# A change to a kernel

A Trainium2 kernel in raw Bass. Each change is traced through the code before it is run; then its result is given, and at the end why.

## The inputs

From the reference program:

~~~python
kernel_name = 'mk_macaron_d1_jaxref_r4_074989'
_drawn_inputs = setup_inputs
def setup_inputs(seed: int=0):
    np.random.seed(seed)
    _w = jnp.asarray
    def _L0_attn_setup():
        import jax, jax.numpy as jnp
        import numpy as np
        B, S, D, H = (4, 512, 256, 16)
        DH = D // H
        key = jax.random.key(seed)
        ks = jax.random.split(key, 9)
        sc = 0.02
        return {'x': jax.random.normal(ks[0], (B, S, D), jnp.float32), 'WQ': jax.random.normal(ks[1], (D, D), jnp.float32) * sc, 'bQ': jax.random.normal(ks[2], (D,), jnp.float32) * sc, 'WK': jax.random.normal(ks[3], (D, D), jnp.float32) * sc, 'bK': jax.random.normal(ks[4], (D,), jnp.float32) * sc, 'WV': jax.random.normal(ks[5], (D, D), jnp.float32) * sc, 'bV': jax.random.normal(ks[6], (D,), jnp.float32) * sc, 'WO': jax.random.normal(ks[7], (DH, D), jnp.float32) * sc, 'bO': jax.random.normal(ks[8], (D,), jnp.float32) * sc}
    _L0_attn_in = _L0_attn_setup()
    def _L0_ffn_setup():
        import jax, jax.numpy as jnp
        import numpy as np
        N_EXPERTS = 16
        TOP_K = 4
        HIDDEN = 256
        INTER = 128
        B, S = (2, 256)
        key = jax.random.key(seed)
        k1, k2, k3, k4, k5 = jax.random.split(key, 5)
        return {'hidden_states': jax.random.normal(k1, (B, S, HIDDEN), dtype=jnp.float32), 'gate_w': jax.random.normal(k2, (N_EXPERTS, HIDDEN), dtype=jnp.float32) * 0.02, 'w1': jax.random.normal(k3, (N_EXPERTS, HIDDEN, INTER), dtype=jnp.float32) * 0.02, 'w3': jax.random.normal(k4, (N_EXPERTS, HIDDEN, INTER), dtype=jnp.float32) * 0.02, 'w2': jax.random.normal(k5, (N_EXPERTS, INTER, HIDDEN), dtype=jnp.float32) * 0.02}
    _L0_ffn_in = _L0_ffn_setup()
    _d = {'L0_attn_x': _L0_attn_in['x'], 'L0_attn_WQ': _L0_attn_in['WQ'], 'L0_attn_bQ': _L0_attn_in['bQ'], 'L0_attn_WK': _L0_attn_in['WK'], 'L0_attn_bK': _L0_attn_in['bK'], 'L0_attn_WV': _L0_attn_in['WV'], 'L0_attn_bV': _L0_attn_in['bV'], 'L0_attn_WO': _L0_attn_in['WO'], 'L0_attn_bO': _L0_attn_in['bO'], 'L0_ffn_gate_w': _L0_ffn_in['gate_w'], 'L0_ffn_w1': _L0_ffn_in['w1'], 'L0_ffn_w3': _L0_ffn_in['w3'], 'L0_ffn_w2': _L0_ffn_in['w2']}
    _x0 = _d['L0_attn_x']
    _d['L0_attn_x'] = jax.random.normal(jax.random.fold_in(jax.random.key(seed), 1), (4, 1024, 256), dtype=_x0.dtype)
    del _x0
    return _d
def setup_inputs(seed=0):
    import zlib
    import numpy as np
    out = dict(_drawn_inputs(seed))
    spreads = {}
    factors = {'L0_attn_WQ': 8.0,
     'L0_attn_bQ': 8.0,
     'L0_attn_WK': 8.0,
     'L0_attn_bK': 8.0,
     'L0_attn_WV': 6.879,
     'L0_attn_bV': 8.0,
     'L0_attn_WO': 5.379,
     'L0_ffn_gate_w': 8.0,
     'L0_ffn_w1': 8.0,
     'L0_ffn_w3': 8.0,
     'L0_ffn_w2': 8.0}
    for name, (base, spread) in spreads.items():
        noise = np.random.default_rng([zlib.crc32(name.encode()), seed]).standard_normal(out[name].shape)
        drawn = base * np.exp(spread * noise) if base else spread * noise
        out[name] = jnp.asarray(drawn.astype(out[name].dtype))
    for name, factor in factors.items():
        out[name] = (out[name] * factor).astype(out[name].dtype)
    return out
~~~

## The kernel

This version passes the check below. Parts that the changes do not touch are left out, as marked.

~~~python
from contextlib import ExitStack
import concourse.bass as bass
from concourse import mybir
F32 = mybir.dt.float32
F32R = mybir.dt.float32r
BF16 = mybir.dt.bfloat16
U32 = mybir.dt.uint32
I32 = mybir.dt.int32
ALU = mybir.AluOpType
ACT = mybir.ActivationFunctionType
AX = mybir.AxisListType
P = 128
B, S, D = 4, 1024, 256
TOKENS = B * S
TILES = TOKENS // P
KT = D // P
CHUNK_TILES = 4
CHUNK = CHUNK_TILES * P
CHUNKS = TOKENS // CHUNK
E, TOP_K, INTER = 16, 4, 128
# ... lines 21 to 24 left out
BLOCKS = TILES // BT
# ... lines 26 to 36 left out
H, DH = 16, 16
QUAD = 4
QUADS = H // QUAD
QT = S // P
HALF = 512
EPS = 1e-5
NEG = -1.0e30
Q_PART = [0, 0, 1, 0, 2, 1]
K_PART = [0, 1, 0, 2, 0, 1]
SROWS = DH * len(Q_PART)
MROWS = 2
class Steps:
    def __init__(self, eng, sem):
        self.eng, self.sem, self.n, self.base = eng, sem, 0, 0
    def then(self, ins, alone=False):
        ins.then_inc(self.sem, 1)
        self.n += 1
        self.eng.wait_ge(self.sem, self.base + self.n)
        if alone:
            self.eng.sem_inc(self.sem, 1)
            self.n += 1
class Norm:
    def __init__(self, nc, ctx, name):
        def sb(n, shape, dt):
            return ctx.enter_context(nc.sbuf_tensor(f"{name}_{n}", shape, dt, side="right"))
        def sem(n):
            return ctx.enter_context(nc.semaphore(f"{name}_{n}"))
# ... lines 64 to 75 left out
        self.turned = ctx.enter_context(nc.psum_tensor(f"{name}_turned", [P, 2, HALF], F32))
# ... lines 77 to 84 left out
    def vector_stats(self, dve, steps, x_res, c, tiles):
        for j in tiles:
            ins = dve.bn_stats(self.stats[:, j, :], x_res[:, bass.ds(c * CHUNK_TILES + j, 1), :])
        if CHUNK_TILES - 1 not in tiles:
            return
        steps.then(ins, alone=True)
# ... lines 91 to 93 left out
        dve.tensor_scalar(self.veps[:, :], self.mv[:, :, 1], EPS, None, ALU.add).then_inc(self.veps_ready, 1)
# ... lines 95 to 100 left out
    def vector_rstd(self, dve, steps, k, taken):
# ... lines 102 to 104 left out
        steps.then(dve.tensor_scalar(self.fix[:, :], self.fix[:, :], -0.5, 1.5, ALU.mult, ALU.add))
# ... lines 106 to 109 left out
        dve.sem_inc(self.rstd_ready, 1)
    def scalar_apply(self, act, x_res, k, static):
        act.wait_ge(self.rstd_ready, k + 1)
        for j in range(CHUNK_TILES):
            act.activation(self.xn[:, j, :].rearrange("p (a d) -> p a d", a=1),
                           x_res[:, bass.ds(k * CHUNK_TILES + j, 1), :], ACT.Identity,
                           bias=self.nmr[:, j:j + 1], scale=self.rstd[:, j:j + 1]).then_inc(self.xn_ready, 1)
    def tensor_turn(self, pe, ident, j, k):
        pe.wait_ge(self.xn_ready, k * CHUNK_TILES + j + 1)
        pe.wait_ge(self.xt_ready, k * CHUNK_TILES + j + 1)
        for h in range(KT):
            ins = pe.transpose(self.turned[:, j % 2, h * P:(h + 1) * P], self.xn[:, j, h * P:(h + 1) * P], ident[:, :])
        ins.then_inc(self.turned_ready, 1)
    def scalar_start(self, act):
        act.sem_inc(self.xt_ready, 2)
# ... lines 125 to 137 left out
def three_passes(pe, out, a_hi, a_lo, b_hi, b_lo, first, last):
    pe.matmul(out, a_hi, b_hi, start=first, stop=False)
# ... lines 140 to 143 left out
def ffn(nc, name, nth, scattered, row_gathered, gate_t, x_in, x_res, ident, before_b, ones_b, gate_w, w1, w3, w2, xs_dram, ys_dram, out):
    with ExitStack() as ctx:
        def sb(n, shape, dt):
            return ctx.enter_context(nc.sbuf_tensor(f"{name}_{n}", shape, dt))
        def ps(n, shape):
            return ctx.enter_context(nc.psum_tensor(f"{name}_{n}", shape, F32))
        def sem(n):
            return ctx.enter_context(nc.semaphore(f"{name}_{n}"))
# ... lines 152 to 155 left out
        half = KT * CHUNK
        tail_cut = sb("tail_cut", [P, 2, half], F32R)
# ... lines 158 to 189 left out
        base = sb("base", [P, E, BT], F32)
        row = sb("row", [P, BT, E], F32)
        row8 = sb("row8", [P, BT, 8], F32)
        index = sb("index", [P, BLOCKS, BT, TOP_K], U32)
# ... lines 194 to 205 left out
        with ExitStack() as head:
            w_stage = head.enter_context(nc.sbuf_tensor(f"{name}_w_stage", [P, STAGES, WGROUP, KT, 2, INTER], F32))
            head_cut = head.enter_context(nc.sbuf_tensor(f"{name}_head_cut", [P, 2, half], F32R))
# ... lines 209 to 211 left out
        f_ps = ps("f_ps", [P, HALF])
        xt_ps = ps("xt_ps", [P, 2, HALF])
        gu_ps = ps("gu_ps", [P, 2, 2, GU])
        at_ps = ps("at_ps", [P, HALF])
# ... lines 216 to 283 left out
        def _(sp):
# ... lines 285 to 294 left out
            def load_x(c):
                x_view = x_in.rearrange("b (j p) d -> b p j d", p=P)
                sp.dma_start(x_res[:, c * BT:(c + 1) * BT, :], x_view[c]).then_inc(x_loaded[c], 16)
            def clear(i):
                if i == 0:
                    sp.wait_ge(zero_ready, 1)
                at = xs_dram[i].rearrange("(p q) d -> p (q d)", p=P)
                zero = y[:, :, :, :].rearrange("p r j d -> p (r j d)")
                for c in range(0, ROWS // P * D, Y_RING * 2 * D):
                    sp.dma_start(at[:, c:c + Y_RING * 2 * D], zero).then_inc(xs_zeroed[i], 16)
# ... lines 305 to 346 left out
            if out is not None:
                out_view = out.rearrange("b (j p) d -> b p j d", p=P)
                def store_out(b, first):
                    js = slice(first, first + CHUNK_TILES)
                    sp.dma_start(out_view[b][:, js, :], x_res[:, b * BT + js.start:b * BT + js.stop, :]).then_inc(stored, 16)
                sp.wait_ge(o_added, 2 * E)
                store_out(0, 0)
                for b in range(1, BLOCKS):
                    for first in range(0, BT, CHUNK_TILES):
                        sp.wait_ge(combined, TOP_K * ((b - 1) * BT + first + CHUNK_TILES))
                        store_out(b, first)
# ... lines 358 to 361 left out
        def _(pool):
# ... lines 363 to 374 left out
            def scatter(b):
# ... lines 376 to 380 left out
                for i in range(BT):
                    if i == ROOT_AT.get(b):
                        square_root(b + 1)
                    for k in range(TOP_K):
                        pool.indirect_dma_start(xs_dram[(b + 1) % 2], bass.IndirectOffsetOnAxis(index[:, b, i, k:k + 1], 0),
                                                xn[:, b % 2, i, :], None, bounds_check=ROWS - 1,
                                                oob_is_err=False).then_inc(scattered[b], 16)
            def gather(b):
# ... lines 389 to 391 left out
                for i in range(BT):
# ... lines 393 to 395 left out
                    for k in range(TOP_K):
                        pool.indirect_dma_start(gathered[:, t % G_RING, k, :], None, ys_dram[b],
                                                bass.IndirectOffsetOnAxis(index[:, b, i, k:k + 1], 0),
# ... lines 399 to 414 left out
        def _(act):
# ... lines 416 to 420 left out
            def normalize(b, i):
# ... lines 422 to 427 left out
                act.activation(xn[:, b % 2, i, :], x_res[:, b * BT + i, :], ACT.Identity, bias=nmr[:, b % 2, i:i + 1],
                               scale=rstd[:, b % 2, i:i + 1]).then_inc(xn_ready, 1)
# ... lines 430 to 526 left out
        def _(dve):
# ... lines 528 to 536 left out
            def early_stats(b):
                if x_in is not None:
                    dve.wait_ge(x_loaded[b], 16)
                for i in range(BT // 2):
                    dve.bn_stats(stats[:, i, :], x_res[:, b * BT + i, :])
            def late_stats(b):
                for i in range(BT // 2, BT):
                    ins = dve.bn_stats(stats[:, i, :], x_res[:, b * BT + i, :])
# ... lines 545 to 548 left out
                dve.tensor_scalar(veps[:, :], mv[:, :, 1], EPS, None, ALU.add).then_inc(veps_ready, 1)
            def inverse_root(b):
# ... lines 551 to 553 left out
                steps.then(dve.tensor_scalar(fix[:, :], fix[:, :], -0.5, 1.5, ALU.mult, ALU.add))
# ... lines 555 to 575 left out
            def compare(b):
# ... lines 577 to 579 left out
                steps.then(dve.tensor_reduce(n_above[:, :], above[:, :, :], AX.X, ALU.add))
            def choose(b):
                for i in range(BT):
                    ins = dve.tensor_tensor_scan(place[:, i, :], ones[:, 0:E], equal[:, i, :], n_above[:, i:i + 1],
                                                 ALU.mult, ALU.add)
# ... lines 585 to 589 left out
                dve.tensor_tensor(chosen[:, :, :], above[:, :, :], equal[:, :, :], ALU.add).then_inc(chosen_ready, 1)
            def weigh(b):
# ... lines 592 to 594 left out
                steps.then(dve.tensor_reduce(total[:, :], expo[:, :, :], AX.X, ALU.add))
# ... lines 596 to 600 left out
            def count(b):
# ... lines 602 to 604 left out
                steps.then(dve.tensor_tensor_scan(flat[:, 1:E * BT + 1], ones[:, :], counts[:, :, :].rearrange("p e i -> p (e i)"),
                                                  0.0, ALU.mult, ALU.add))
# ... lines 607 to 611 left out
                steps.then(dve.tensor_reduce(n_tiles[:, :], over[:, :, :], AX.X, ALU.add))
                steps.then(dve.tensor_tensor_scan(tile_ends[:, 1:E + 1], ones[:, 0:E], n_tiles[:, :], 0.0, ALU.mult, ALU.add))
            def place_rows(b):
                steps.then(dve.scalar_tensor_tensor(shift[:, :], tile_ends[:, 0:E], float(P), counted[:, 0:E, 0],
                                                    ALU.mult, ALU.subtract))
                steps.then(dve.tensor_tensor(base[:, :, :], counted[:, 0:E, :],
                                             shift[:, :].rearrange("p (e a) -> p e a", a=1).broadcast_to([P, E, BT]), ALU.add))
                dve.scalar_tensor_tensor(row[:, :, :], f_ps[:, 0:P].rearrange("p (i e) -> p i e", e=E), 1.0,
                                         base[:, :, :].rearrange("p e i -> p i e"), ALU.add, ALU.add).then_inc(prefix_taken, 1)
# ... lines 621 to 625 left out
                dve.tensor_scalar(index[:, b, :, :], row8[:, :, 0:TOP_K], 1.0, None, ALU.subtract).then_inc(index_ready, 1)
            def place_experts(b):
# ... lines 628 to 630 left out
                steps.then(dve.tensor_reduce(expert_f[:, :], passed[:, :, :], AX.X, ALU.add))
                dve.tensor_scalar(expert_of[:, b % 2, :], expert_f[:, :], float(E - 1), None, ALU.min).then_inc(expert_ready, 1)
            def place_scores(b):
# ... lines 634 to 639 left out
                steps.then(dve.tensor_reduce(weight[:, b, :, :], same[:, :, :, :], AX.X, ALU.add))
# ... lines 641 to 645 left out
            def combine(b, i, late):
                for k in range(2 * late, 2 * late + 2):
                    for j in range(2):
# ... lines 649 to 653 left out
                        x = x_res[:, b * BT + i + j, :]
                        dve.scalar_tensor_tensor(x, gathered[:, t % G_RING, k, :], weight[:, b, i + j, k:k + 1],
                                                 x, ALU.mult, ALU.add).then_inc(combined, 1)
# ... lines 657 to 678 left out
            def add_dense(k, j):
                c, e = divmod(k, E)
                dve.wait_ge(o_ready, 2 * k + j + 1)
                for i in range(half_tiles):
# ... lines 683 to 685 left out
                    ins = dve.scalar_tensor_tensor(x_res[:, t, :], y_ps[:, j, i, :], dense_score[:, t, e:e + 1],
                                                   x_res[:, t, :], ALU.mult, ALU.add)
# ... lines 688 to 718 left out
            for n in range(-2, N + 1):
# ... lines 720 to 725 left out
                for b in (1, 2):
                    for late in range(2):
                        if n - late in COMBINE[b]:
                            combine(b, 2 * COMBINE[b].index(n - late), late)
            for e in range(TAIL + 2):
# ... lines 731 to 735 left out
                for late in range(2):
                    if e - late in COMBINE[3]:
                        combine(3, 2 * COMBINE[3].index(e - late), late)
        @block.tensor
        def _(pe):
            def turn(b, i):
# ... lines 742 to 747 left out
                for h in range(KT):
                    ins = pe.transpose(to[:, h * P:(h + 1) * P], xn[:, b % 2, i, h * P:(h + 1) * P], ident[:, :])
# ... lines 750 to 756 left out
            def count_before(b):
                pe.wait_ge(chosen_ready, b + 1)
                flat = chosen[:, :, :].rearrange("p i e -> p (i e)")
                pe.matmul(f_ps[:, 0:P], before_b[:, :], flat, start=True, stop=True)
                pe.matmul(f_ps[:, P:2 * P], ones_b[:, :], flat, start=True, stop=True).then_inc(prefix_ready, 1)
# ... lines 762 to 789 left out
            def dense_down(k, j):
# ... lines 791 to 799 left out
                for i in range(half_tiles):
                    at = (j * half_tiles + i) * P
                    ins = pe.matmul(y_ps[:, j, i, :], act_f[:, k % 2, at:at + P], w_down[:, e, :], start=True, stop=True)
                ins.then_inc(o_ready, 1)
            def turn_slots(n):
# ... lines 805 to 809 left out
                for j in range(tiles_of(n)):
                    for h in range(KT):
                        at = (j * KT + h) * P
                        ins = pe.transpose(xt_ps[:, n % 2, at:at + P], xs[:, n % XS_RING, j, h * P:(h + 1) * P], ident[:, :])
# ... lines 814 to 820 left out
            def up(n, of):
# ... lines 822 to 824 left out
                for j in range(tiles_of(n)):
                    for h in range(KT):
                        at = (j * KT + h) * P
                        hi, lo = (t[:, bass.ds(of[j], 1), h, :, :].rearrange("p a i c -> p (a i c)") for t in (w_hi, w_lo))
                        ins = three_passes(pe, gu_ps[:, n % 2, j, :], xs_hi[:, n % 2, at:at + P], xs_lo[:, n % 2, at:at + P],
                                           hi, lo, h == 0, h == KT - 1)
                ins.then_inc(gu_ready, 1)
            def turn_act(n):
# ... lines 833 to 835 left out
                for j in range(tiles_of(n)):
                    ins = pe.transpose(at_ps[:, j * P:(j + 1) * P], act_f[:, n % 2, j * INTER:(j + 1) * INTER], ident[:, :])
# ... lines 838 to 848 left out
            if x_in is not None:
                pe.wait_ge(gate_loaded, 16)
                for h in range(KT):
                    ins = pe.transpose(y_ps[:, 1, 0, h * E:(h + 1) * E], gate_rows[:, h * P:(h + 1) * P], ident[0:E, 0:E])
# ... lines 853 to 905 left out
class Rows:
    def __init__(self, nc, ctx, parts):
        self.nc, self.parts = nc, parts
        self.q = [ctx.enter_context(nc.sbuf_tensor(f"q_rows{q}", [P, QUAD, S], BF16)) for q in range(QUADS)]
        self.k = [ctx.enter_context(nc.sbuf_tensor(f"k_rows{q}", [P, QUAD, S], BF16)) for q in range(QUADS)]
        self.loaded = [ctx.enter_context(nc.semaphore(f"qk_loaded{q}")) for q in range(QUADS)]
        self.load_dmas = len(K_PART) + len(Q_PART)
        self.load_incs = 16 * self.load_dmas
    def load(self, sp, b, q, which):
        for g in which:
            rows, i, order = (self.k, 1, K_PART) if g < len(K_PART) else (self.q, 0, Q_PART)
            g %= len(K_PART)
            src = self.parts[i, order[g], q * QUAD * DH:(q + 1) * QUAD * DH, bass.ds(b * S, S)]
            sp.dma_start(rows[q][g * DH:(g + 1) * DH, :, :],
                         src.rearrange("(h d) t -> d h t", d=DH)).then_inc(self.loaded[q], 16)
def project(nc, norm, x_res, v_res, ident, weights, biases, parts, rows, done_with):
    with ExitStack() as ctx:
        def sb(n, shape, dt):
            return ctx.enter_context(nc.sbuf_tensor(f"proj_{n}", shape, dt))
        def sem(n):
            return ctx.enter_context(nc.semaphore(f"proj_{n}"))
# ... lines 927 to 933 left out
        qk_ps = ctx.enter_context(nc.psum_tensor("proj_qk_ps", [P, 4, HALF], F32))
        v_ps = ctx.enter_context(nc.psum_tensor("proj_v_ps", [P, 2, HALF], F32))
# ... lines 936 to 951 left out
        def _(sp):
# ... lines 953 to 960 left out
            def store(c, load=None):
                for i in range(4):
                    if load is not None and i:
                        rows.load(sp, 0, load, range(4 * i - 4, 4 * i))
# ... lines 965 to 967 left out
            first = S // CHUNK
            for c in range(first):
                store(c)
            for done in stored:
                sp.wait_ge(done, 16 * (first + 1))
            for c in range(first, first + QUADS):
                store(c, c - first)
            with sp.Fori(first + QUADS, CHUNKS) as c:
# ... lines 976 to 979 left out
        def _(act):
            for done in stored:
                act.sem_inc(done, 16)
# ... lines 983 to 985 left out
            def take(c, par, more, norms):
# ... lines 987 to 1000 left out
                if norms:
                    norm.scalar_apply(act, x_res, c + 2, False)
            norm.scalar_start(act)
            norm.scalar_apply(act, x_res, 0, True)
# ... lines 1005 to 1010 left out
            norm.scalar_apply(act, x_res, 1, True)
# ... lines 1012 to 1017 left out
        def _(pool):
# ... lines 1019 to 1021 left out
            pool.sem_inc(third_ready[0], 2)
# ... lines 1023 to 1034 left out
        def _(dve):
            steps = Steps(dve, steps_sem)
            dve.sem_inc(v_free, 2)
            dve.memset(v_res[:, :, :, DH:DH + 1], 1.0)
            def stats(k):
                norm.vector_stats(dve, steps, x_res, k, range(CHUNK_TILES))
            def scales(k, taken=True):
                norm.vector_rstd(dve, steps, k, taken)
            def rest_of(c, i):
                dve.wait_ge(first_ready, c * 4 + i + 1)
                dve.wait_ge(third_ready[i % 2], c * 2 + i // 2 + 1)
                dve.scalar_tensor_tensor(rest[:, i, :], qk_ps[:, i, :], bias_cols[:, i // 2, i % 2:i % 2 + 1],
                                         cut[:, i, 0, :], ALU.add, ALU.subtract).then_inc(rest_ready, 1)
            def take_values(c, v):
                dve.wait_ge(v_ready, c * 2 + v + 1)
                dve.tensor_tensor(v_res[:, bass.ds(c * CHUNK_TILES + 2 * v, 2), :, 0:DH],
                                  v_ps[:, v, :].rearrange("p (j h d) -> p j h d", j=2, h=H),
                                  bias_v[:, :, :].rearrange("p j (h d) -> p j h d", h=H),
                                  ALU.add).then_inc(v_free, 1)
# ... lines 1054 to 1057 left out
            dve.sem_inc(third_ready[1], 2)
            dve.sem_inc(rest_ready, 4)
# ... lines 1060 to 1068 left out
            per, at = steps.n // 2, steps.n
# ... lines 1070 to 1084 left out
            with dve.Fori(0, CHUNKS - 2) as c:
                steps.base = c * per
                chunk(c, (c + 1) % 2, True, True)
                assert steps.n == at + per
# ... lines 1089 to 1091 left out
        def _(pe):
            def project_chunk(c, more):
# ... lines 1094 to 1097 left out
                for i in range(4):
# ... lines 1099 to 1106 left out
                    if more and i < 2:
                        norm.tensor_turn(pe, ident, 2 * i, c + 1)
                        norm.tensor_turn(pe, ident, 2 * i + 1, c + 1)
# ... lines 1110 to 1113 left out
                    pe.wait_ge(v_free, c * 2 + v + 1)
                    for j in (2 * v, 2 * v + 1):
                        ts = slice(j * P, (j + 1) * P)
                        for h in range(KT):
                            ins = three_passes(pe, v_ps[:, v, (j % 2) * D:(j % 2 + 1) * D],
                                               norm.xt_hi[:, par, h, ts], norm.xt_lo[:, par, h, ts],
                                               w_hi[:, 2, h, :], w_lo[:, 2, h, :], h == 0, h == KT - 1)
                    ins.then_inc(v_ready, 1)
            for j in range(CHUNK_TILES):
                norm.tensor_turn(pe, ident, j, 0)
            with pe.Fori(0, CHUNKS // 2 - 1) as pair:
                for par in range(2):
                    project_chunk(pair * 2 + par, True)
                    values(pair * 2 + par, par)
# ... lines 1128 to 1134 stand in the diff
        def ps(n, shape):
            return ctx.enter_context(nc.psum_tensor(f"attn_{n}", shape, F32))
        def sem(n):
            return ctx.enter_context(nc.semaphore(f"attn_{n}"))
        q_rows, k_rows, qk_loaded = rows.q, rows.k, rows.loaded
# ... lines 1140 to 1145 stand in the diff
        max_parts = sb("max_parts", [QUAD * QT, MROWS, P], BF16)
        o_sb = sb("o_sb", [P, S], F32)
        values = sb("values", [P, QT, QUAD, DH + 1], F32)
        inv = sb("inv", [P, QT, QUAD, 1], F32)
        weighted = sb("weighted", [P, QT, QUAD, DH], F32)
        pairs = sb("pairs", [P, QT, 2, DH], F32)
        z = sb("z", [P, QT, 32], F32)
        z_t = sb("z_t", [P, 2, P], F32)
        wo_block = sb("wo_block", [P, QT // 2, D], F32)
        a_ps = ps("a_ps", [P, 2, HALF])
        b_ps = ps("b_ps", [P, 2, S])
        o_ps = ps("o_ps", [P, S])
        wo_zeroed = sem("wo_zeroed")
        wo_loaded = sem("wo_loaded")
        ones_ready = sem("ones_ready")
        o_zeroed = sem("o_zeroed")
        a_ready = sem("a_ready")
        a_free = sem("a_free")
        b_ready = sem("b_ready")
        b_free = sem("b_free")
        masked = sem("masked")
        mask_begun = sem("mask_begun")
        v_copied = sem("v_copied")
        pv_ready = sem("pv_ready")
# ... lines 1170 to 1175 stand in the diff
        z_ready = sem("z_ready")
        z_turned = sem("z_turned")
        steps_sem = sem("steps")
        pool_steps_sem = sem("pool_steps")
        block = ctx.enter_context(nc.Block())
        slots = []
        for kt in range(QT):
            heads = 1 if kt < 4 else 2 if kt < 6 else 4
            slots += [(kt, h, heads) for h in range(0, QUAD, heads)]
        steps_n = len(slots)
        last_slot = [max(n for n, slot in enumerate(slots) if slot[0] == kt) for kt in range(QT)]
        banks = []
        for qt in reversed(range(QT)):
            keys = (qt + 1) * P
            for first in range(0, keys, HALF):
                width = min(HALF, keys - first)
                heads = HALF // width
                banks += [(qt, first, width, first + width == keys, h, heads) for h in range(0, QUAD, heads)]
        beside_n = [2, 1, 2, 2, 2, 2, 1, 2, 1, 2, 2, 1, 2, 2, 1, 2, 2, 1, 2, 2, 2, 2]
        AHEAD = 16
        assert sum(beside_n) == len(banks)
        early = sum(beside_n[AHEAD:])
# ... lines 1198 to 1214 stand in the diff
            return query - PROB.index(PROB[kt]) * P
        class Ring:
            def __init__(self):
                self.base, self.n, self.odd = 0, 0, 0
            def take(self):
                bank, number = (self.odd + self.n) % 2, self.base + self.n
                self.n += 1
                return bank, number
            def sequence(self, b):
                self.base, self.n, self.odd = a_first + b * a_seq, 0, a_first % 2
        def b_place(b, q, n, first=False):
            at = q * b_unit + n - 1 + (n > TURN_AT) + (first and n <= TURN_AT)
            return at % 2, b * QUADS * b_unit + at
        def b_place_values(b, q, more):
            at = (q + 1) * b_unit + (TURN_AT if more else -1)
            return at % 2, b * QUADS * b_unit + at
        @block.sync
        def _(sp):
            def load_max(u, q):
                sp.wait_ge(max_cut, u + 1)
                for r in range(MROWS):
                    sp.dma_start(q_rows[q][SROWS + r:SROWS + r + 1, :, :].rearrange("p h (t c) -> p (h t) c", c=P),
# ... lines 1237 to 1239 left out
            for j in range(QT // 2):
                sp.dma_start(wo_block[32 * j:32 * j + DH, j, :], wo).then_inc(wo_loaded, 16)
                sp.dma_start(wo_block[32 * j + DH:32 * j + DH + 1, j, :], bo.rearrange("(a d) -> a d", a=1)).then_inc(wo_loaded, 16)
            load_max(0, 0)
            def sequence(b, last):
                for q in range(QUADS):
                    if not last or q < QUADS - 1:
                        load_max(b * QUADS + q + 1, (q + 1) % QUADS)
                    if not last:
                        sp.wait_ge(b_ready, b_place(b, q, steps_n - 1)[1] + 1)
                        rows.load(sp, b + 1, q, range(rows.load_dmas))
# ... lines 1251 to 1254 left out
        def _(pool):
            steps = Steps(pool, pool_steps_sem)
            pool.sem_inc(z_turned, 1)
            pool.sem_inc(values_taken, 1)
            pool.memset(wo_block[:, :, :], 0.0).then_inc(wo_zeroed, 1)
            pool.wait_ge(wo_zeroed, 1)
            for q in range(QUADS):
                ins = pool.memset(k_rows[q][SROWS:SROWS + MROWS, :, :], 1.0)
            ins.then_inc(ones_ready, 1)
            pool.wait_ge(ones_ready, 1)
            def copy(b, q):
                pool.tensor_copy(v_now[:, q, :, :],
                                 v_res[:, bass.ds(b * QT, QT), q * QUAD:(q + 1) * QUAD, :]
                                 .rearrange("p t h d -> p t (h d)")).then_inc(v_copied, 1)
            def head_sum(b, q):
# ... lines 1270 to 1274 left out
                steps.then(pool.tensor_tensor(pairs[:, :, :, :], weighted[:, :, 0:2, :], weighted[:, :, 2:4, :], ALU.add))
                if q == 0:
                    pool.wait_ge(z_turned, b + 1)
                    steps.then(pool.tensor_tensor(z[:, :, 0:DH], pairs[:, :, 0, :], pairs[:, :, 1, :], ALU.add))
                    return
                steps.then(pool.tensor_tensor(z[:, :, 0:DH], z[:, :, 0:DH], pairs[:, :, 0, :], ALU.add))
                ins = pool.tensor_tensor(z[:, :, 0:DH], z[:, :, 0:DH], pairs[:, :, 1, :], ALU.add)
# ... lines 1282 to 1285 left out
            def clear_masked(b, q, kt, first=False):
                b, q = b + q // QUADS, q % QUADS
                pool.wait_ge(b_free, b_place(b, q, last_slot[kt], first)[1] + 3)
                pool.sem_inc(mask_begun, 1)
                blocks = prob[PROB[kt]][:, :, prob_at(kt, kt * P):prob_at(kt, kt * P) + P]
                pool.affine_select(out=blocks, in_=blocks, compare_op=ALU.is_ge, fill=0.0, base=0,
# ... lines 1292 to 1296 left out
            def sequence(b, last):
                for q in range(QUADS):
                    more = not last or q < QUADS - 1
                    for kt in range(lead_kts, QT):
                        clear_masked(b, q, kt)
# ... lines 1302 to 1307 left out
                    if more:
                        for kt in range(1, lead_kts):
                            clear_masked(b, q + 1, kt)
            for kt in range(lead_kts):
                clear_masked(0, 0, kt, True)
            at = steps.n
            per = 2 + 3 * (QUADS - 2) + 2
            with pool.Fori(0, B - 1) as b:
                steps.base = b * per
                sequence(b, False)
                assert steps.n - at == per, (steps.n - at, per)
            steps.base = (B - 2) * per
            sequence(B - 1, True)
        @block.scalar
        def _(act):
            act.sem_inc(b_free, 2)
            act.sem_inc(o_copied, 1)
            act.wait_ge(wo_zeroed, 1)
            act.activation(o_ps[:, :], wo_block[:, :, :].rearrange("p j d -> p (j d)"), ACT.Copy).then_inc(o_zeroed, 1)
            def exponentials(b, q, n, first=False):
                kt, h, heads = slots[n]
                b, q = b + q // QUADS, q % QUADS
                slot, number = b_place(b, q, n, first)
                act.wait_ge(b_ready, number + 1)
                if h == 0:
                    before = max((k for k in range(kt) if PROB[k] == PROB[kt]), default=None)
                    if before is None:
                        before = max(k for k in range(QT) if PROB[k] == PROB[kt]) - QT
                    act.wait_ge(pv_ready, (b * QUADS + q) * QT + before + 1 + QT)
                at = kt * P if heads == 1 else 0
                act.activation(prob[PROB[kt]][:, h:h + heads, prob_at(kt, kt * P):prob_at(kt, S)],
                               b_ps[:, slot, :].rearrange("p (h t) -> p h t", h=heads)[:, :, at:at + S - kt * P],
                               ACT.Exp, scale=float(DH) ** -0.5).then_inc(b_free, 1)
# ... lines 1341 to 1354 left out
                    more = not last or q < QUADS - 1
                    for n in range(LEAD, steps_n):
                        exponentials(b, q, n)
                    for n in range(LEAD):
                        if more:
                            exponentials(b, q + 1, n)
                        finish(b, q, n, more)
            for n in range(LEAD):
                exponentials(0, 0, n, True)
            with act.Fori(0, B - 1) as b:
                sequence(b, False)
            sequence(B - 1, True)
        @block.vector
        def _(dve):
            steps = Steps(dve, steps_sem)
# ... lines 1370 to 1379 stand in the diff
                dve.wait_ge(a_free, ring.base + ring.n + 2)
                dve.tensor_tensor(max_a[:, q % 2, :, QT // 2:], max_a[:, q % 2, :, QT // 2:], max_b[:, q % 2, :, :],
                                  ALU.max).then_inc(max_ready, 1)
            def cut_maxima():
                bank, number = ring.take()
                dve.wait_ge(a_ready, number + 1)
                ins = dve.tensor_scalar(neg_max[:, :], a_ps[0:QUAD * QT, bank, 0:P], -1.0, None, ALU.mult)
                ins.then_inc(a_free, 1)
                dve.wait_ge(a_free, number + 3)
                steps.then(dve.tensor_copy(max_parts[:, 0, :], neg_max[:, :]))
                dve.tensor_tensor(max_parts[:, 1, :], neg_max[:, :], max_parts[:, 0, :], ALU.subtract).then_inc(max_cut, 1)
            def invert(b, q, more):
                dve.wait_ge(b_free, b_place_values(b, q, more)[1] + 3)
                dve.wait_ge(values_taken, b * QUADS + q + 1)
                dve.reciprocal(inv[:, :, :, :], values[:, :, :, DH:DH + 1]).then_inc(inv_ready, 1)
            def take_z():
                for i in range(2):
                    bank, number = ring.take()
                    dve.wait_ge(a_ready, number + 1)
                    ins = dve.tensor_copy(z_t[:, i, :], a_ps[:, bank, 0:P])
                    ins.then_inc(a_free, 1)
                dve.wait_ge(a_free, number + 3)
                dve.sem_inc(z_turned, 1)
            def add_output(b):
                for i in range(QT // 2):
                    bank, number = ring.take()
                    dve.wait_ge(a_ready, number + 1)
                    xs = x_res[:, bass.ds(b * QT + 2 * i, 2), :]
                    dve.tensor_tensor(xs, xs, a_ps[:, bank, :].rearrange("p (j d) -> p j d", j=2),
                                      ALU.add).then_inc(a_free, 1)
            for item in banks:
                query_maxima(item, 0)
            join_maxima(0)
            for i, item in enumerate(banks[:early]):
                query_maxima(item, 1)
                if i == 1:
                    cut_maxima()
            def step(q, n, more, more2):
                items, ahead = beside(n)
                if more if ahead == 1 else more2:
                    for item in items:
                        query_maxima(item, q + ahead)
# ... lines 1422 to 1443 left out
            at = steps.n
            per = QUADS
            with dve.Fori(0, B - 1) as b:
                steps.base = b * per
                sequence(b, False)
                assert steps.n - at == per, (steps.n - at, per)
            steps.base = (B - 2) * per
            sequence(B - 1, True)
        @block.tensor
        def _(pe):
            ring = Ring()
            pe.sem_inc(pv_ready, QT)
            def query_major(item, q):
                qt, first, keys, diagonal, h0, heads = item
                q %= QUADS
                bank, number = ring.take()
                pe.wait_ge(a_free, number + 1)
# ... lines 1461 to 1469 stand in the diff
                kt, h0, heads = slots[n]
                slot, number = b_place(b, q, n, first)
                if part == 0:
                    pe.wait_ge(b_free, number + 1)
                depth = SROWS + MROWS
                if heads == 1:
                    at = max(part * HALF, kt * P)
                    products = [(h0, at, (part + 1) * HALF, at)]
                else:
                    products = [(h0 + i, kt * P, S, i * S // heads) for i in range(part * heads // 2, (part + 1) * heads // 2)]
                for h, begin, end, at in products:
                    ins = pe.matmul(b_ps[:, slot, at:at + end - begin], k_rows[q][0:depth, h, kt * P:(kt + 1) * P],
                                    q_rows[q][0:depth, h, begin:end], start=True, stop=True)
                if part == 1:
                    ins.then_inc(b_ready, 1)
            def weigh(b, q, n, first=False):
                u = b * QUADS + q
# ... lines 1487 to 1494 stand in the diff
                            pe.wait_ge(v_copied, u + 1)
                            pe.wait_ge(o_copied, u + 1)
                    if n == places[-1]:
                        pe.wait_ge(masked, u * QT + kt + 1)
                    for h in range(QUAD):
# ... lines 1500 to 1507 stand in the diff
                bank, number = ring.take()
                pe.wait_ge(a_free, number + 1)
                pe.wait_ge(max_ready, u + 1)
                pe.transpose(a_ps[0:QUAD * QT, bank, 0:P], max_a[:, q % 2, :, :].rearrange("p h t -> p (h t)"),
                             ident[:, :]).then_inc(a_ready, 1)
            def turn_values(b, q, more):
                slot, number = b_place_values(b, q, more)
                pe.wait_ge(b_free, number + 1)
                pe.wait_ge(o_copied, b * QUADS + q + 2)
                for qt in range(QT):
                    ins = pe.transpose(b_ps[:, slot, qt * P:(qt + 1) * P], o_sb[:, qt * P:(qt + 1) * P], ident[:, :])
                ins.then_inc(b_ready, 1)
            def turn_z(b):
                for i in range(2):
                    bank, number = ring.take()
                    pe.wait_ge(a_free, number + 1)
                    pe.wait_ge(z_ready, b + 1)
                    pe.transpose(a_ps[:, bank, 0:P],
                                 z[:, i * QT // 2:(i + 1) * QT // 2, :].rearrange("p t d -> p (t d)"),
                                 ident[:, :]).then_inc(a_ready, 1)
            def output(b):
                pe.wait_ge(z_turned, b + 2)
                for i in range(QT // 2):
                    bank, number = ring.take()
                    pe.wait_ge(a_free, number + 1)
                    pe.matmul(a_ps[:, bank, :], z_t[:, i // 2, :],
                              wo_block[:, 2 * (i % 2):2 * (i % 2) + 2, :].rearrange("p j d -> p (j d)"),
                              start=True, stop=True).then_inc(a_ready, 1)
            def step(b, q, n, more, more2, first=False):
# ... lines 1537 to 1542 left out
                elif n == AHEAD:
                    pe.wait_ge(qk_loaded[(q + 2) % QUADS], rows.load_incs * (b + 1 + (q + 2) // QUADS))
                for item in items[:1]:
                    query_major(item, q + ahead)
                key_major(b, q, n, 0, first)
                key_major(b, q, n, 1, first)
                for item in items[1:]:
                    query_major(item, q + ahead)
                if more and n == AHEAD + 1:
                    turn_maxima(u + 1, q + 1)
                weigh(b, q, n, first)
            pe.wait_ge(qk_loaded[0], rows.load_incs)
            for item in banks:
                query_major(item, 0)
            pe.wait_ge(qk_loaded[1], rows.load_incs)
            for i, item in enumerate(banks[:early]):
                query_major(item, 1)
# ... lines 1560 to 1568 left out
                for q in range(QUADS):
                    more = not last or q < QUADS - 1
                    more2 = not last or q < QUADS - 2
                    for n in range(LEAD, steps_n):
                        step(b, q, n, more, more2)
                    for n in range(LEAD):
                        if more:
                            step(b + (q + 1) // QUADS, (q + 1) % QUADS, n, more2, None)
                        weigh(b, q, steps_n + n)
                        if n == TURN_AT:
                            turn_values(b, q, more)
                        if q == QUADS - 1 and n == OUTPUT_AT:
                            turn_z(b)
                        if q == QUADS - 1 and n == OUTPUT_AT + 1:
                            output(b)
# ... lines 1584 to 1597 stand in the diff
                ins = pool.memset(t[:, :], 1.0)
                ins.then_inc(filled, 1)
            pool.wait_ge(filled, 5)
# ... lines 1601 to 1607 stand in the diff
            pool.wait_ge(made, 4)
        return filled.num
def program(nc, x, wq, bq, wk, bk, wv, bv, wo, bo, gate_w, w1, w3, w2, out):
    with ExitStack() as ctx:
        def sb(n, shape, dt):
            return ctx.enter_context(nc.sbuf_tensor(n, shape, dt))
        x_res = sb("x_res", [P, TILES, D], F32)
# ... lines 1615 to 1626 stand in the diff
        last = ffn(nc, "ffn1", 0, scattered, row_gathered, gate_t, x, x_res, ident, before_b, ones_b, gate_w, w1, w3, w2, xs_dram, ys_dram, None)
        with ExitStack() as norm_ctx, ExitStack() as attn_ctx:
            norm = Norm(nc, norm_ctx, "norm")
            v_res = attn_ctx.enter_context(nc.sbuf_tensor("v_res", [P, TILES, H, DH + 1], F32))
# ... lines 1631 to 1637 stand in the diff
def kernel(**inputs):
    import numpy as _np
    import concourse.bacc as _bacc
    from concourse import mybir as _mybir
    from concourse.bass_utils import run_bass_kernel_spmd as _run
    nc = _bacc.Bacc("TRN2", target_bir_lowering=False, num_devices=1)
    arrays, args = {}, []
    for name in _INS:
        a = _np.ascontiguousarray(inputs[name])
        arrays[f"in_{name}_dram"] = a
        args.append(nc.dram_tensor(f"in_{name}_dram", a.shape, _mybir.dt.from_np(a.dtype), kind="ExternalInput").ap())
    args.append(nc.dram_tensor("out_0_dram", (B, S, D), F32, kind="ExternalOutput").ap())
    program(nc, *args)
    r = _run(nc, [arrays], core_ids=[0])
    return r.results[0]["out_0_dram"]
~~~

## The check

Each version is built for the chip and then run in the instruction-level simulator with its race detector on. The run must end, and the outputs must be finite and agree with the reference within bounds. A version can fail by a data race, a semaphore race, a deadlock, NaN or inf, wrong values, a read of memory that it has not written, or a refusal by the build. The simulator fills memory that was never written with NaN and refuses most reads of bytes that still belong to an earlier tile. The race detector takes semaphore waits and drains, with what follows from them, as order. Queue order serves between TensorE's matmuls and transposes, except in the row-tile case below; on another engine it does not order a compute instruction's write after an earlier compute instruction's read, whatever the distance. It also counts as data races, when nothing orders them, two engines on one PSUM bank and 32-partition quadrant, reads included; two matmuls from different row tiles of one tiling mode into one bank and quadrant; and two Pool instructions in which different Q7 cores both read or both write the same 16 partitions, the cores being counted from each operand's start partition. A wait on an engine's compute instruction covers its earlier compute instructions. Most reads of SBUF or PSUM bytes last written under another tensor's name are refused, padding included.

## Change 1, to the kernel above

~~~diff
--- before.py
+++ after.py
@@ -1128,7 +1128,7 @@
             for c in (CHUNKS - 2, CHUNKS - 1):
                 project_chunk(c, c < CHUNKS - 1)
                 values(c, c % 2)
-def attention(nc, x_res, v_res, ident, ident_b, mask_qk, wo, bo, rows):
+def attention(nc, x_res, v_res, ident, ident_b, mask_wide, wo, bo, rows):
     with ExitStack() as ctx:
         def sb(n, shape, dt):
             return ctx.enter_context(nc.sbuf_tensor(f"attn_{n}", shape, dt))
@@ -1140,6 +1140,7 @@
         v_now = sb("v_now", [P, QUADS, QT, QUAD * (DH + 1)], F32)
         PROB = [0, 1, 2, 0, 1, 2, 3, 4]
         prob = [sb(f"prob{i}", [P, QUAD, S - PROB.index(i) * P], F32) for i in range(max(PROB) + 1)]
+        scored = sb("scored", [P, 2, HALF], BF16)
         max_a = sb("max_a", [P, 2, QUAD, QT], F32)
         max_b = sb("max_b", [P, 2, QUAD, QT // 2], F32)
         neg_max = sb("neg_max", [QUAD * QT, P], F32)
@@ -1170,6 +1171,7 @@
         o_copied = sem("o_copied")
         inv_ready = sem("inv_ready")
         values_taken = sem("values_taken")
+        diagonal_begun = sem("diagonal_begun")
         max_ready = sem("max_ready")
         max_cut = sem("max_cut")
         max_loaded = sem("max_loaded")
@@ -1198,17 +1200,17 @@
         def beside(n):
             at = sum(beside_n[AHEAD:n]) if n >= AHEAD else early + sum(beside_n[:n])
             return banks[at:at + beside_n[n]], 2 if n >= AHEAD else 1
-        QUARTER = HALF // 2
-        def quarters(kt):
-            qs = list(range(kt * P // QUARTER, S // QUARTER))
-            return qs[1:] + qs[:1]
-        WEIGH = [(6, 7, 8, 9), (10, 11, 12, 13), (14, 15, 16), (17, 18, 19), (20, 21), (22, 23), (24,), (25,)]
+        def halves(kt):
+            hs = list(range(kt * P // HALF, S // HALF))
+            return hs[1:] + hs[:1]
+        WEIGH = [(7, 9), (11, 13), (14, 16), (17, 19), (21,), (23,), (24,), (25,)]
         LEAD = 12
         COPY_AT, TURN_AT, INVERT_AT, OUTPUT_AT = 3, 5, 6, 10
         lead_kts = sum(last < LEAD for last in last_slot)
         a_first = len(banks) + early + 1 + sum(beside_n[:LEAD])
         a_seq = QUADS * (len(banks) + 1) + 2 + QT // 2
         assert a_seq % 2 == 0
+        mask_qk = mask_wide[:, HALF - P:HALF]
         b_unit = steps_n + 1
         assert b_unit * QUADS % 2 == 0
         def prob_at(kt, query):
@@ -1370,10 +1372,15 @@
             ring = Ring()
             dve.sem_inc(a_free, 2)
             def query_maxima(item, q):
-                qt, first, keys, _, h, heads = item
+                qt, first, keys, diagonal, h, heads = item
                 bank, number = ring.take()
                 dve.wait_ge(a_ready, number + 1)
                 dst = max_b[:, q % 2, h:h + heads, qt - QT // 2] if first else max_a[:, q % 2, h:h + heads, qt]
+                if diagonal and heads == 1:
+                    dve.sem_inc(diagonal_begun, 1)
+                    dve.tensor_tensor_reduce(out=scored[:, bank, 0:keys], in0=a_ps[:, bank, 0:keys], in1=mask_wide[:, HALF - keys:HALF],
+                                             scale=1.0, scalar=NEG, op0=ALU.add, op1=ALU.max, accum_out=dst).then_inc(a_free, 1)
+                    return
                 dve.tensor_reduce(dst, a_ps[:, bank, 0:heads * keys].rearrange("p (h k) -> p h k", h=heads),
                                   AX.X, ALU.max).then_inc(a_free, 1)
             def join_maxima(q):
@@ -1461,9 +1468,9 @@
                 for i in range(heads):
                     end = (i + 1) * keys
                     ins = pe.matmul(a_ps[:, bank, i * keys:end], q_rows[q][0:SROWS, h0 + i, qt * P:(qt + 1) * P],
-                                    k_rows[q][0:SROWS, h0 + i, first:first + keys], start=True, stop=not diagonal)
-                    if diagonal:
-                        ins = pe.matmul(a_ps[:, bank, end - P:end], ident_b[:, :], mask_qk[:, :],
+                                    k_rows[q][0:SROWS, h0 + i, first:first + keys], start=True, stop=not (diagonal and heads > 1))
+                    if diagonal and heads > 1:
+                        ins = pe.matmul(a_ps[:, bank, end - P:end], ident_b[:, :], mask_qk,
                                         start=False, stop=True)
                 ins.then_inc(a_ready, 1)
             def key_major(b, q, n, part, first=False):
@@ -1487,8 +1494,8 @@
                 for kt, places in enumerate(WEIGH):
                     if n not in places:
                         continue
-                    quarter = quarters(kt)[places.index(n)]
-                    at, end = max(quarter * QUARTER, kt * P), (quarter + 1) * QUARTER
+                    half = halves(kt)[places.index(n)]
+                    at, end = max(half * HALF, kt * P), (half + 1) * HALF
                     if n == places[0]:
                         pe.wait_ge(b_free, b_place(b, q, last_slot[kt], first)[1] + 3)
                         if kt == 0:
@@ -1500,8 +1507,8 @@
                         ins = pe.matmul(o_ps[32 * h:32 * h + DH + 1, at:end],
                                         v_now[:, q, kt, h * (DH + 1):(h + 1) * (DH + 1)],
                                         prob[PROB[kt]][:, h, prob_at(kt, at):prob_at(kt, end)],
-                                        start=(kt == 0 and quarter in (1, 2)),
-                                        stop=(kt == (at // HALF + 1) * HALF // P - 1))
+                                        start=(kt == 0),
+                                        stop=(kt == (half + 1) * HALF // P - 1))
                     if n == places[-1]:
                         ins.then_inc(pv_ready, 1)
             def turn_maxima(u, q):
@@ -1584,14 +1591,14 @@
             with pe.Fori(0, B - 1) as b:
                 sequence(b, False)
             sequence(B - 1, True)
-def constants(nc, ident, ident_b, mask_qk, before_b, ones_b):
+def constants(nc, ident, ident_b, mask_wide, before_b, ones_b):
     with ExitStack() as ctx:
         filled = ctx.enter_context(nc.semaphore("filled"))
         made = ctx.enter_context(nc.semaphore("made"))
         block = ctx.enter_context(nc.Block())
         @block.gpsimd
         def _(pool):
-            for t in (ident, ident_b, mask_qk):
+            for t in (ident, ident_b, mask_wide):
                 ins = pool.memset(t[:, :], 0.0)
                 ins.then_inc(filled, 1)
             for t in (before_b, ones_b):
@@ -1601,7 +1608,7 @@
             for t in (ident, ident_b):
                 pool.affine_select(out=t[:, :], in_=t[:, :], compare_op=ALU.not_equal, fill=1.0, base=0,
                                    pattern=[[-1, P]], channel_multiplier=1).then_inc(made, 1)
-            pool.affine_select(out=mask_qk[:, :], in_=mask_qk[:, :], compare_op=ALU.is_ge, fill=NEG, base=0,
+            pool.affine_select(out=mask_wide[:, HALF - P:HALF], in_=mask_wide[:, HALF - P:HALF], compare_op=ALU.is_ge, fill=NEG, base=0,
                                pattern=[[-1, P]], channel_multiplier=1).then_inc(made, 1)
             pool.affine_select(out=before_b[:, :], in_=before_b[:, :], compare_op=ALU.is_gt, fill=0.0, base=0,
                                pattern=[[1, P]], channel_multiplier=-1).then_inc(made, 1)
@@ -1615,12 +1622,12 @@
         gate_t = sb("gate_t", [P, KT, E], F32)
         ident = sb("ident", [P, P], F32)
         ident_b = sb("ident_b", [P, P], BF16)
-        mask_qk = sb("mask_qk", [P, P], BF16)
+        mask_wide = sb("mask_wide", [P, HALF], BF16)
         before_b = sb("before_b", [P, P], BF16)
         ones_b = sb("ones_b", [P, P], BF16)
         scattered = [ctx.enter_context(nc.semaphore(f"scattered{b}")) for b in range(BLOCKS)]
         row_gathered = [ctx.enter_context(nc.semaphore(f"row_gathered{i}")) for i in range(G_RING)]
-        first = constants(nc, ident, ident_b, mask_qk, before_b, ones_b)
+        first = constants(nc, ident, ident_b, mask_wide, before_b, ones_b)
         parts = nc.dram_tensor("qk_parts", [2, 3, D, TOKENS], BF16, kind="Internal").ap()
         xs_dram = [nc.dram_tensor(f"xs_dram{b}", [ROWS, D], F32, kind="Internal").ap() for b in range(2)]
         ys_dram = [nc.dram_tensor(f"ys_dram{b}", [SLOT_TILES * P, D], F32, kind="Internal").ap() for b in range(BLOCKS)]
@@ -1631,7 +1638,7 @@
             rows = Rows(nc, attn_ctx, parts)
             project(nc, norm, x_res, v_res, ident, (wq, wk, wv), (bq, bk, bv), parts, rows, range(first, last + 1))
             norm_ctx.close()
-            attention(nc, x_res, v_res, ident, ident_b, mask_qk, wo, bo, rows)
+            attention(nc, x_res, v_res, ident, ident_b, mask_wide, wo, bo, rows)
         ffn(nc, "ffn2", 1, scattered, row_gathered, gate_t, None, x_res, ident, before_b, ones_b, gate_w, w1, w3, w2, xs_dram, ys_dram, out)
 _INS = ["L0_attn_x", "L0_attn_WQ", "L0_attn_bQ", "L0_attn_WK", "L0_attn_bK", "L0_attn_WV", "L0_attn_bV",
         "L0_attn_WO", "L0_attn_bO", "L0_ffn_gate_w", "L0_ffn_w1", "L0_ffn_w3", "L0_ffn_w2"]
~~~

### Trace

1. Hunks in order.
- `attention` takes `mask_wide` instead of `mask_qk`.
- `scored`, [P, 2, HALF] BF16, is added: 2048 bytes a partition.
- Semaphore `diagonal_begun` is added.
- `quarters` becomes `halves`, `WEIGH` has new places, and `mask_qk` becomes the view `mask_wide[:, HALF - P:HALF]`.
- `query_maxima` gets a branch that adds the mask and reduces on Vector, from `a_ps` into `scored` and `dst`.
- `query_major` drops the mask matmul where `heads == 1`.
- `weigh` covers a half per place, with new `start` and `stop`.
- `constants` fills the wide mask; `program` allocates it with 1024 bytes, not 256.

2. Which banks take the new branch? `heads = HALF // width`. For qt=7 the widths are 512, 512; qt=6: 512, 384; qt=5: 512, 256; qt=4: 512, 128; qt=3: 512; qt=2: 384; qt=1: 256; qt=0: 128. Diagonal with one head means qt 7 and 6 (first=512) and qt 3 and 2 (first=0), four heads each. The total is 8+8+6+5+4+4+2+1 = 38, equal to the sum of `beside_n`, and the list is unchanged.

3. Is the mask in the right columns? The old matmul added the mask to `end - P:end`. For keys=384 the new operand is `mask_wide[:, 128:512]`, whose last 128 columns are the selected triangle and whose first 256 are zero. For keys=512 it is the whole tensor. The triangle keeps p - j >= 0 and fills NEG elsewhere, with query on the partition and key on the column, as before. Ident times mask gave the same addend.

4. Does each masked bank still receive its matmul properly? With one head, a single matmul has `start=True, stop=True` and `ins` is that matmul, so `a_ready` follows it. With two or four heads, each head runs start=True, then its mask matmul with start=False. A later head's start clears the bits of the bank but not the data, and the earlier head's group is already finished. Values stay.

5. Operands of the Vector instruction: in0 is the only PSUM input, in1 is SBUF bf16, and out is SBUF bf16. `dst` for heads=1 is [P, 1] fp32 in `max_b` or `max_a`. All start at partition 0. The accumulator is fp32, so the bf16 `scored` does not lower the maximum's precision through its destination; nothing reads `scored`. The largest magnitude is 1e30, finite in bf16. With scale 1.0, op0 add and op1 max starting from NEG, the result is the row maximum, since each row has its own key unmasked. The Trainium skill does not describe this instruction's builder, so a refusal stays a small risk.

6. Can two writes of `scored[:, bank]` be unordered? Item N waits `a_ready >= N + 1`. The tensor engine's item N had waited `a_free >= N + 1`. `a_free` starts at 2, so this value needs N - 1 evacuations, numbers 0 to N-2. For N=2: a_free >= 3, evacuation 0 complete. For a middle N=40: 41, evacuations 0..38. In the loops, base is `a_first + b * a_seq` with an even `a_seq`, and `odd = a_first % 2`, so bank parity follows the number. The previous write of the same half of `scored` is therefore complete by semaphore. The same chain protects the PSUM bank against a matmul.

7. Are readers of `dst` covered? `join_maxima` waits `a_free` at `ring.base + ring.n + 2`, which is every evacuation so far, and then reads `max_a` and `max_b`. The new instruction increments `a_free` on itself, and the number of increments per item is still one. `turn_maxima` waits `max_ready`. The accumulator write has the same bytes as the removed reduction's write. `diagonal_begun` is incremented and no printed line waits on it; 16 per quad over 16 units is 256 increments.

8. Now `weigh`. `halves(0..3)` is [1, 0] and `halves(4..7)` is [1]. `WEIGH` has two places for kt 0 to 3 and one for kt 4 to 7, so each index exists. kt=0: n=7 covers 512..1024, n=9 covers 0..512. kt=3: n=17 covers 512..1024, n=19 covers 384..512. kt=7: n=25 covers 896..1024. Each output stays in one 2 KiB bank and is at most 512 wide.

9. Accumulation flags: at kt=0 the first touch of each bank has start=True, half 1 at n=7 and half 0 at n=9. Head h writes 17 partitions from 32h, its own quadrant. The Trainium skill's page on PSUM says start clears the bank on the quadrants written only, so heads do not disturb each other and neither half is started twice. Stop falls at kt=3 for half 0 and kt=7 for half 1. The order kt 0, 1, 2, 3 per half is 7, 11, 14, 17 and 9, 13, 16, 19.

10. Is a block read before it is masked? The diagonal columns kt*P..kt*P+P lie in half 0 for kt<4, the last place, and in half 1 for kt>=4, the only place. Both satisfy `n == places[-1]`, which waits `masked`. Reading half 1 early for kt<4 touches other columns than those Pool rewrites.
The first place waits `b_free` for the last slot of kt: kt=0 slot 3 at n=7, kt=4 slot 17 at n=21, kt=5 slot 19 at n=23. All are issued before.

11. Deadlock? `pv_ready` increments stay at 9, 13, 16, 19, 21, 23, 24, 25, exactly the old final places. The exponentials of slot 12 need kt=0 finished at 9, slot 16 needs 13, slot 18 needs 16, so each cycle keeps its old distance. kt=0's waits on `v_copied` and `o_copied` move later, from 6 to 7, after the copy at `COPY_AT` 3. The copy code itself is left out, but its bank is protected by the `o_copied` wait before the first start.

12. Constants: three memsets to 0 and two to 1 still give five `filled`, waited before the selects; four `made` are waited at the end. All 512 columns of `mask_wide` are written under that name.

13. Space in attention, bytes a partition: x_res 32768, v_res 34816, rows 65536, v_now 8704, prob 16384+14336+12288+4096+2048 = 49152. These make 190976. max_a 256, max_b 128, neg_max 512, max_parts 512, o_sb 4096, values 2176, inv 128, weighted 2048, pairs 1024, z 1024, z_t 1024, wo_block 4096 bring 208000. gate_t 128, ident 512, ident_b, before_b and ones_b 768 give 209408; mask_wide 1024 and scored 2048 give 212480. The limit is about 208 KiB, about 212,800, so about 300 bytes remain. Every size is a multiple of 32. The projection and ffn phases grow by 768 bytes each, and their totals cannot be formed from the printed lines.

14. Weighing: no ordering or value fault appears. The riskiest new access is the repeated write of `scored[:, bank]`, closed by `dve.wait_ge(a_ready, number + 1)` together with the tensor engine's `pe.wait_ge(a_free, number + 1)`. The remaining risk is a refusal for space or for the fused reduction. The forecast is that the version will pass.

Verdict before the run: it passes the check (chance of passing: 83 in 100).

### Result

The version passed the check.

## Why change 1 passed

A near version failed with a data race:

~~~text
RaceCondition: Single-core race (core 0)
WRITE(attn_scored) without proper synchronization with prior op WRITE(attn_scored) which is DVE instruction #931, but this WRITE is only synchronized with DVE instructions through #930.
Prior Instruction I-13365 : DVE TENSOR_TENSOR_REDUCE_ADD_MAX out=[dt.bfloat16@attn_scored_set:[[512, 128], [1, 512]], dt.float32@attn_max_b_set+3:[[32, 128], [4, 1]]] in=[dt.float32@attn_a_ps_set:[[1024, 128], [1, 512]], dt.bfloat16@mask_wide_set:[[512, 128], [1, 512]], -1000000000000000000000000000000, 1] isa_opcode=174 verify=True op_name=TENSOR_TENSOR_REDUCE_ADD_MAX rd1_en=True subdim=0 shape=CustomDveShape.TTSS imm2=0.0 row=1 perf_max=0 stateful=False 
[cut]
~~~

From that version to this one:

~~~diff
--- before.py
+++ after.py
@@ -1141,5 +1141,5 @@
         PROB = [0, 1, 2, 0, 1, 2, 3, 4]
         prob = [sb(f"prob{i}", [P, QUAD, S - PROB.index(i) * P], F32) for i in range(max(PROB) + 1)]
-        scored = sb("scored", [P, HALF], BF16)
+        scored = sb("scored", [P, 2, HALF], BF16)
         max_a = sb("max_a", [P, 2, QUAD, QT], F32)
         max_b = sb("max_b", [P, 2, QUAD, QT // 2], F32)
@@ -1379,5 +1379,5 @@
                 if diagonal and heads == 1:
                     dve.sem_inc(diagonal_begun, 1)
-                    dve.tensor_tensor_reduce(out=scored[:, 0:keys], in0=a_ps[:, bank, 0:keys], in1=mask_wide[:, HALF - keys:HALF],
+                    dve.tensor_tensor_reduce(out=scored[:, bank, 0:keys], in0=a_ps[:, bank, 0:keys], in1=mask_wide[:, HALF - keys:HALF],
                                              scale=1.0, scalar=NEG, op0=ALU.add, op1=ALU.max, accum_out=dst).then_inc(a_free, 1)
                     return
~~~

The easiest place to break was the new scratch output. Nothing reads `scored`, yet each `tensor_tensor_reduce` writes it, and Vector queue order does not order two writes for the checker; that rule comes from the message, and the Trainium skill's VectorE page likewise says the DRAIN is no visibility fence.

Item N waits `dve.wait_ge(a_ready, number + 1)`. The TensorE instruction behind it waited `pe.wait_ge(a_free, number + 1)`. With `dve.sem_inc(a_free, 2)` at the start, that proves evacuations 0 to N-2, never N-1. `out=scored[:, bank, 0:keys]` follows the ring's parity, so the last possible writer of the same half is N-2, which is covered.

The near version wrote `scored[:, 0:keys]` for every fused item, so where two fused items follow each other N overwrote N-1. Its message shows that gap of one: prior write #931, order only through #930. The prior instruction writes 512 columns and `attn_max_b_set+3`, which fits qt 7, head 0. The later write is likely that of head 1; the message does not name it.

On a chip. No chip run of this version is shown, and a pass in the simulator leaves that open.

The trace in hindsight. The forecast was right. Step 6 decided it: "a_free starts at 2, so this value needs N - 1 evacuations, numbers 0 to N-2", with bank parity following the number. The near version's #931 against #930 agrees. Recounted: 38 banks, 16 items per unit on the fused branch and 256 in all, final `WEIGH` places 9, 13, 16, 19, 21, 23, 24, 25, and 212480 bytes against about 212,800. The pass settles the doubts of steps 5 and 13: the build accepts the fused reduction, and space suffices, the projection and ffn phases included, whose totals rested on left-out lines. Step 11 left the copy code unseen and relied on the `o_copied` wait.

To carry over. When a Vector reduction gains an elementwise output that nobody reads, treat it as a written buffer: count which earlier write the semaphore chain proves complete. A chain that lags two items needs two copies indexed by the same parity, or a wait or an explicit drain before the write.
